# A change to a kernel

A Trainium2 kernel in raw Bass. Each change is traced through the code before it is run; then its result is given, and at the end why.

## The kernel

This version passes the check below. Parts that the changes do not touch are left out, as marked.

~~~python
from contextlib import ExitStack
import concourse.bass as bass
import numpy as np
from concourse import mybir
F32 = mybir.dt.float32
F32R = mybir.dt.float32r
I32 = mybir.dt.int32
U8 = mybir.dt.uint8
ALU = mybir.AluOpType
ACT = mybir.ActivationFunctionType
AX_X = mybir.AxisListType.X
P = 128
BANK = 512
B, S, H = 32, 32, 512
TOK = B * S
TT = TOK // P
BT = P // S
KC = H // P
# ... lines 19 to 22 left out
D, HQ, HK = 128, 32, 8
REP = HQ // HK
QW = REP * D
WE = QW + 2 * D
QK = QW + D
PAGES, PS, NPP = 64, 32, 16
L = NPP * PS
KEYS = L + S
NCH = L // P
PPT = P // PS
QS = REP * S
PG = NPP + 1
# ... lines 35 to 39 left out
HALF = D // 2
# ... lines 41 to 46 left out
def f32(ap):
    return ap.bitcast(F32)
class Bench:
    def __init__(self, nc, ctx, prefix):
        self.nc, self.ctx, self.prefix = nc, ctx, prefix
    def sb(self, name, shape, dt=F32):
        return self.ctx.enter_context(self.nc.sbuf_tensor(f"{self.prefix}_{name}", shape, dt))
    def psum(self, name, shape):
        return self.ctx.enter_context(self.nc.psum_tensor(f"{self.prefix}_{name}", shape, F32))
    def sem(self, name):
        return self.ctx.enter_context(self.nc.semaphore(f"{self.prefix}_{name}"))
class Region:
    def __init__(self, nc, prefix, first, size):
        self.nc, self.prefix, self.at, self.end = nc, prefix, first, first + size
    def sb(self, name, shape, dt=F32):
        size = -(-4 * int(np.prod(shape[1:])) // 32) * 32
        assert self.at + size <= self.end, (name, self.at + size - self.end)
        tile = self.nc.alloc_sbuf_tensor_at(f"{self.prefix}_{name}", shape, dt, offset=self.at)
        self.at += size
        return tile
def three_pass(pe, out, w_hi, w_lo, x_hi, x_lo, first, last):
# ... lines 68 to 79 stand in the diff
        fetched = [w1n] + [Region(nc, "lay", at_w1 + i * 4 * KC * H, 4 * KC * H).sb(f"fetched{i}", [P, KC, H]) for i in range(2)]
        RING = len(fetched)
        w1_hi, w1_lo = w1[:, 0], w1[:, 1]
        at_a = nc.sbuf_base
# ... lines 84 to 86 left out
        after_a = Region(nc, "lay", at_a, nc.sbuf_base - at_a)
        low_t = after_a.sb("low_t", [P, TT, P])
        bw_t = after_a.sb("bw_t", [P, H])
        bw_n = m.sb("bw_n", [R, H])
        lab_i = m.sb("lab_i", [P, B], I32)
# ... lines 92 to 97 stand in the diff
        X_PARTS = 4
        W0_TILES = {"dve": range(0, TT // 2), "act": range(TT // 2, TT)}
        w2a = m.sb("w2a", [P, 2, BT, H])
        spare = spare_a[:, 0:2 * H], spare_b[:, 0:2 * H]
        picked = [[w2a[:, r, b] for b in range(BT)] for r in range(2)]
# ... lines 103 to 109 stand in the diff
        pos = m.sb("pos", [P, TT])
# ... lines 111 to 117 stand in the diff
        w0_zero = m.sem("w0_zero")
        pads_zero = m.sem("pads_zero")
# ... lines 120 to 129 left out
        split_lo = m.sem("split_lo")
# ... lines 131 to 144 left out
        rope_no = m.sem("rope_no")
        prep = m.sem("prep")
# ... lines 147 to 152 stand in the diff
        for t in range(TT):
            uses += ([("L0", t + 1)] if t + 1 < TT else []) + [("x1T", t)]
        uses += [("low", t) for t in range(TT)]
        uses += [("lowT", t) for t in range(TT)]
        uses += [("L1", t) for t in range(TT)] + [("x2T", 0)]
        for t in range(TT):
            uses += ([("x2T", t + 1)] if t + 1 < TT else []) + [("L2", t)] + ([("x3T", t - 1)] if t else [])
        uses += [("x3T", TT - 1)]
        pos_of = {u: i for i, u in enumerate(uses)}
        splits = [u for u in uses if u[0] in ("x1T", "x3T")]
        split_no = {u: i + 1 for i, u in enumerate(splits)}
        def drained(u):
            kind, i = u
            if kind in ("L0", "L1", "L2"):
                return x_new, TT * int(kind[1]) + i + 1
            if u in split_no:
                return split_lo, split_no[u]
            return {"low": low_ready, "lowT": lowt_ready, "x2T": x2_turned}[kind], i + 1
# ... lines 171 to 195 left out
        def blocks_of(tiles, state):
            for i, s in enumerate(state):
                t, r = tiles[0] + i // BT, slice(i % BT * S, (i % BT + 1) * S)
                yield i // BT, i % BT == BT - 1, w0[r, t, r], w0_all[r, bass.ds(s, 1), :].rearrange("p a d -> p (a d)")
        with nc.Block() as block:
            @block.sync
            def _(sp):
                sp.dma_start(idx[:, 0, :], inp["itok_B_0_15"].rearrange("(a b) -> a b", a=1)).then_inc(idx_in, 16)
                sp.dma_start(idx[:, 1, :], inp["itok_B_3_7"].rearrange("(a b) -> a b", a=1)).then_inc(idx_in, 16)
                x_rows = inp["x"].rearrange("(t b) c h -> (b c) t h", b=BT)
                for i in range(X_PARTS):
                    part = slice(i * TT // X_PARTS, (i + 1) * TT // X_PARTS)
                    sp.dma_start(x[:, part], x_rows[:, part]).then_inc(x_in[i], 16)
                sp.dma_start(a_n[:], inp["lora_a_t"].rearrange("(k p) r -> p k r", p=P)).then_inc(a_in, 16)
                sp.dma_start(lab_i[:], inp["itok_B_0_2"].partition_broadcast(P)).then_inc(lab_in, 16)
                sp.dma_start(bw_n[:], inp["lora_b_t"]).then_inc(bw_in, 16)
# ... lines 212 to 218 stand in the diff
                sp.wait_ge(idx_in, 32)
                adapter = adapters(mybir.EngineType.SP, FETCHED)
                sp.wait_ge(tables_made, 8)
                fetch(0)
                sp.wait_ge(written, pos_of[("L1", TT - 1)] + 1)
                fetch(1)
                fetch(2)
                for t in range(TT):
                    sp.wait_ge(x_new, 2 * TT + t + 1)
# ... lines 228 to 235 stand in the diff
                g.memset(w0, 0.0).then_inc(w0_zero, 1)
                g.memset(ident[:], 0.0).then_inc(ident_made, 1)
                pool.wait_ge(ident_made, 1)
                g.affine_select(out=ident[:], in_=ident[:], compare_op=ALU.not_equal, fill=1.0, base=0,
# ... lines 240 to 247 left out
                g.tensor_tensor(a_lo[:], a_n[:], f32(a_hi[:]), ALU.subtract).then_inc(a_split, 1)
                pool.wait_ge(written, pos_of[("low", TT - 1)] + 1)
# ... lines 250 to 255 left out
                lo, hi = slice(0, HALF), slice(HALF, D)
                def table(i, half, values, weights):
                    w = weights.rearrange("p (a d) -> p a d", a=1).broadcast_to([P, TT, HALF])
                    g.tensor_tensor(tabs[:, i, :, half], values, w, ALU.mult).then_inc(tables_made, 1)
# ... lines 260 to 265 left out
            def _(pe):
                def end(u, ins):
                    ins.then_inc(written, 1)
                pe.wait_ge(ident_made, 2)
                for n, u in enumerate(uses):
                    kind, i = u
                    bank = ps[n % 8]
                    if n >= 8:
                        pe.wait_ge(*drained(uses[n - 8]))
# ... lines 275 to 280 left out
                    elif kind in ("x1T", "x2T", "x3T"):
                        pe.wait_ge(x_new, TT * (int(kind[1]) - 1) + i + 1)
# ... lines 283 to 285 left out
                    elif kind == "low":
                        if i == 0:
                            pe.wait_ge(a_split, 2)
                        pe.wait_ge(split_lo, split_no[("x1T", i)])
                        tok = slice(i * P, (i + 1) * P)
# ... lines 291 to 297 left out
                    elif kind == "L1":
                        pe.wait_ge(split_lo, split_no[("x1T", i)])
# ... lines 300 to 302 left out
                        tok = slice(i * P, (i + 1) * P)
                        for k in range(KC):
                            three_pass(pe, bank[:], xT_hi[:, k, tok], xT_lo[:, k, tok], w1_hi[:, k, :], w1_lo[:, k, :],
                                       k == 0, False)
                        end(u, pe.matmul(bank[:], low_t[:, i, :], bw_t[:], start=False, stop=True))
                    elif kind == "L2":
                        pe.wait_ge(x2_turned, i + 1)
                        pe.wait_ge(w2_fetched[i % RING], (i // RING + 1) * 16)
                        for k in range(KC):
# ... lines 312 to 314 left out
                            for b in range(BT):
                                r = slice(b * S, (b + 1) * S)
                                t = pe.matmul(bank[r, :], x2t[i % 2][:, k, r], weights_of(i, b, k), start=(k == 0), stop=(k == KC - 1))
# ... lines 318 to 323 stand in the diff
                act.wait_ge(idx_in, 32)
                state = states(mybir.EngineType.Activation, W0_TILES["act"])
                act.wait_ge(w0_zero, 1)
                act.wait_ge(w0_all_in, 16)
                for t, last, block_of_w0, weights in blocks_of(W0_TILES["act"], state):
                    placed = act.activation(block_of_w0, weights, ACT.Copy)
                    if last:
                        placed.then_inc(w0_placed["act"], 1)
                def pick(g):
                    t, k = divmod(g, KC)
                    if g >= SLOTS:
# ... lines 335 to 340 stand in the diff
                        act.wait_ge(written, i + 1)
                        if kind == "x3T" and j == 0:
                            act.wait_ge(written, pos_of[("L1", TT - 1)] + 1)
                        act.activation(xT_hi[:, :, j * P:(j + 1) * P], bank[:].rearrange("p (k t) -> p k t", k=KC),
                                       ACT.Copy).then_inc(split_hi, 1)
                    elif kind == "low" and j < KC:
                        if j == 0:
                            act.wait_ge(w1_in, 16)
                        act.activation(w1_hi[:, j, :], w1n[:, j, :], ACT.Copy).then_inc(w1_hi_done, 1)
                    elif kind == "low" and j == KC:
                        act.wait_ge(w1_lo_done, KC)
                        act.dma_start(inv[:], inp["rope_inv_freq"].partition_broadcast(P)).then_inc(rope_in, 16)
                        act.dma_start(len_i[:], inp["itok_B_207_1644"].partition_broadcast(P)).then_inc(rope_in, 16)
                        act.dma_start(nw[:, 0, :], inp["L3_cond_q_norm_w"].partition_broadcast(P)).then_inc(rope_in, 16)
                        act.dma_start(nw[:, 1, :], inp["L3_cond_k_norm_w"].partition_broadcast(P)).then_inc(rope_in, 16)
                    elif kind == "L1" and j == 0:
# ... lines 357 to 363 left out
                    elif kind == "x2T":
                        act.wait_ge(written, i + 1)
                        if j == 0:
                            act.wait_ge(lowt_ready, TT)
                        if j >= 2:
                            act.wait_ge(written, pos_of[("L2", j - 2)] + 1)
                        act.activation(x2t[j % 2], bank[:].rearrange("p (k t) -> p k t", k=KC), ACT.Copy).then_inc(x2_turned, 1)
# ... lines 371 to 376 stand in the diff
                n = [0]
                def link(ins):
# ... lines 379 to 381 left out
                def labels():
                    dve.wait_ge(lab_in, 16)
                    for b in range(BT):
                        r = slice(b * S, (b + 1) * S)
                        t = v.tensor_copy(lab[r, :], lab_i[r, :].rearrange("p (t b) -> p t b", b=BT)[:, :, b])
                    t.then_inc(lab_ready, 1)
                def angles():
# ... lines 389 to 392 left out
                    for b in range(BT):
                        r = slice(b * S, (b + 1) * S)
                        link(v.tensor_copy(pos[r, :], len_i[r, :].rearrange("p (t b) -> p t b", b=BT)[:, :, b]))
                    link(v.tensor_scalar(pos[:], pos[:], base[:, 0:1], None, ALU.add))
                    for t in range(TT):
                        v.tensor_scalar(angle[:, t, :], inv[:], pos[:, t:t + 1], None, ALU.mult)
# ... lines 399 to 401 left out
                def reduce(k, quarter, phase):
# ... lines 403 to 405 left out
                    link(v.tensor_scalar(turns, turns, MAGIC, None, ALU.subtract))
# ... lines 407 to 410 left out
                def pick(g):
                    t, k = divmod(g, KC)
                    if g >= SLOTS:
# ... lines 414 to 419 stand in the diff
                dve.wait_ge(w0_all_in, 16)
                for t, last, block_of_w0, weights in blocks_of(W0_TILES["dve"], state):
                    placed = v.tensor_copy(block_of_w0, weights)
                    if last:
                        placed.then_inc(w0_placed["dve"], 1)
                for i, u in enumerate(uses):
                    bank, kind, j = ps[i % 8], *u
# ... lines 427 to 436 left out
                    if kind == "L2" and j + 1 < TT:
                        for g in range(j * KC + SLOTS, (j + 1) * KC + SLOTS - 1):
# ... lines 439 to 444 stand in the diff
                            dve.wait_ge(x_in[j // (TT // X_PARTS)], 16)
                        if int(kind[1]):
                            dve.wait_ge(x_new, TT * int(kind[1]))
# ... lines 448 to 453 stand in the diff
                        v.tensor_tensor(xT_lo[:, :, t], bank[:].rearrange("p (k t) -> p k t", k=KC), f32(xT_hi[:, :, t]),
                                        ALU.subtract).then_inc(split_lo, 1)
                    elif kind == "low":
                        if j < KC:
                            dve.wait_ge(w1_hi_done, j + 1)
                            v.tensor_tensor(w1_lo[:, j, :], w1n[:, j, :], f32(w1_hi[:, j, :]), ALU.subtract).then_inc(w1_lo_done, 1)
                        dve.wait_ge(written, i + 1)
# ... lines 461 to 471 left out
                    elif kind == "lowT":
                        dve.wait_ge(written, i + 1)
# ... lines 474 to 485 left out
def load_value_page(eng, inp, tile, j, offset, sem):
    r = slice(j % PPT * PS, (j % PPT + 1) * PS)
    eng.dma_start(tile[r, j // PPT, :].bitcast(U8), page_at(inp["L3_cond_v_cache"], offset, PS)).then_inc(sem, 16)
def load_head(eng, inp, c, tile, sem):
    src = inp["wqkv_t"][bass.ds(c, 1)].rearrange("a (k p) e -> p (a k) e", p=P)
    eng.dma_start(tile, src).then_inc(sem, 16)
SL = 8
WO = 2 * 4 * (HQ // SL) * H
# ... lines 494 to 500 stand in the diff
    AHEAD = 4
# ... lines 502 to 505 left out
    with ExitStack() as ctx:
# ... lines 507 to 511 left out
        TABS = 4 * 4 * TT * D
        WT = 2 * 4 * KC * WE
        at_x, at_tabs = first, first + 2 * ROWS
        at_w1, at_w0 = at_tabs + TABS, at_tabs + TABS + WT
        at_wn1 = at_w0 + WT
# ... lines 517 to 526 stand in the diff
        tb = [work.sb(f"tb{i}", [P, QK]) for i in range(2)]
        qn = [work.sb(f"qn{i}", [P, QK]) for i in range(2)]
# ... lines 529 to 535 left out
        free = Region(nc, "att", at_free, first + size - at_free)
        kT = [kT0, free.sb("kT1", [P, PG, HK, PS])]
        q = [q0, free.sb("q1", [P, HK, QS])]
# ... lines 539 to 541 left out
        lens = free.sb("lens", [P, B])
# ... lines 543 to 560 left out
        inv = after_x.sb("inv", [P, B * HK])
# ... lines 562 to 567 left out
        WG = 2
# ... lines 569 to 575 left out
        o_n.append(by_batch(q0[:].rearrange("p h q -> p (h q)")))
        inv_rows.append(by_batch(q[1][:].rearrange("p h q -> p (h q)")))
        x3 = [q0[:].rearrange("p h q -> p (h q)")[:, i * H:(i + 1) * H] for i in range(2)]
        after_kT1 = Region(nc, "out", at_free, 4 * PG * HK * PS)
# ... lines 580 to 585 left out
        raw = [at_x, at_x + GROUP_BYTES, at_room_b, at_room_b + GROUP_BYTES, at_prob, at_wn1, at_masks, at_w1]
        wo = [Region(nc, "out", a, GROUP_BYTES).sb(f"wo{i}", [P, CS, H]) for i, a in enumerate(raw)]
        places = [at_w1 - GROUP_BYTES] + [at_work + i * GROUP_BYTES for i in range(3)]
        places += [raw[0], raw[1], at_w0, at_w0 + GROUP_BYTES]
        places += [raw[2], raw[3], at_w1 + GROUP_BYTES, at_w0 + 2 * GROUP_BYTES]
        places += [raw[4], raw[5], at_prob + GROUP_BYTES, at_prob + 2 * GROUP_BYTES]
        RAW_OF_PLACE = {4: 0, 5: 1, 8: 2, 9: 3, 12: 4, 13: 5}
# ... lines 593 to 606 stand in the diff
        q_squared = m.sem("q_squared")
        squared = m.sem("squared")
# ... lines 609 to 612 left out
        normed = m.sem("normed")
        pool_step = m.sem("pool_step")
# ... lines 615 to 621 stand in the diff
        k_in = [m.sem(f"k_in{i}") for i in range(2)]
        q_in = [m.sem(f"q_in{i}") for i in range(2)]
# ... lines 624 to 631 left out
        padded = m.sem("padded")
# ... lines 633 to 666 left out
        P_UNROLL = 2 * TT
# ... lines 668 to 675 left out
        def loop(eng, body):
            last = HK // 2 - 1
# ... lines 678 to 713 left out
        def load_keys(eng, b, slot, pages):
            load_new_keys(eng, q_d, k_d, b, q[slot], kT[slot], q_in[slot], k_in[slot])
            for j, page in enumerate(pages):
# ... lines 717 to 727 left out
        with nc.Block() as block:
            @block.sync
# ... lines 730 to 744 stand in the diff
                        for i in range(NPP - ACT_PAGES):
                            load_value_page(sp, inp, vc[1], i, pages1[i], v_in[1])
                    sp.wait_ge(q_staged, n + 3)
                    tile = slice(t * BT, (t + 1) * BT)
# ... lines 749 to 769 left out
                for slot in range(2):
                    sp.sem_inc(o_stored[slot], 16)
# ... lines 772 to 801 left out
                def load_x3(t, s):
                    sp.dma_start(x3[s], x3_d[bass.ds(t, 1)].rearrange("a p h -> (a p) h")).then_inc(x3_in[s], 16)
# ... lines 804 to 811 left out
                sp.wait_ge(q_split, (B - 1) * HK)
                sp.wait_ge(k_split, (B - 1) * HK)
# ... lines 814 to 818 left out
                sp.wait_ge(q_split, B * HK)
                load_inv(0, 2)
                store_o(B - 2)
                sp.wait_ge(valued, (B - 1) * HK)
                load_wo(sp, inp, 2, wo[2], wo_in[2])
                load_wo(sp, inp, 3, wo[3], wo_in[3])
                sp.wait_ge(new_turned, B * HK // GROUP)
                load_wo(sp, inp, 4, wo[4], wo_in[4])
                sp.wait_ge(scored, B * HK)
                load_wo(sp, inp, 5, wo[5], wo_in[5])
                sp.wait_ge(o_lo_done, 1)
                sp.sem_inc(o_in[0], 16)
                sp.sem_inc(inv_in[0], 16)
# ... lines 832 to 836 left out
                sp.wait_ge(exped, B * HK)
                load_wo(sp, inp, 6, wo[6], wo_in[6])
                sp.wait_ge(valued, B * HK)
# ... lines 840 to 869 left out
                for slot in range(2):
                    sp.wait_ge(o_stored[slot], (B // 2 + 1) * 16)
# ... lines 872 to 880 left out
            def _(pool):
# ... lines 882 to 889 left out
                def body(it, j, tail):
                    n, s = it * P_UNROLL + j, j % 2
                    last = tail and j == P_UNROLL - 1
# ... lines 893 to 907 left out
                def split(j, n):
                    pool.wait_ge(k_hi_done, n + 1)
                    g.tensor_tensor(k_lo[j % SPLITS][:], kT[j // HK % 2][:, :, j % HK, :], f32(k_hi[j % SPLITS][:]),
                                    ALU.subtract).then_inc(k_split, 1)
                pool.wait_ge(k_split_first, BY_DVE)
                pool.sem_inc(k_split, BY_DVE)
# ... lines 914 to 927 left out
                def split_w_lo(c):
                    s = c * WG // CS
                    pool.wait_ge(w_hi, c + 1)
                    g.tensor_tensor(wo_lo[c][:], wo[s][:, c * WG % CS:c * WG % CS + WG, :], f32(wo_hi[c][:]), ALU.subtract).then_inc(w_lo_pool, 1)
# ... lines 932 to 939 left out
            def _(pe):
# ... lines 941 to 957 left out
                def turn_new(j, group, bank):
                    pe.wait_ge(gathered, group + 1)
                    pe.transpose(bank[:, 0:P], pn[j // GROUP % 2][:].rearrange("p h t -> p (h t)"), ident[:]).then_inc(new_turned, 1)
                def turn_inv(half, bank):
                    pe.wait_ge(inverted, (half + 1) * B // 2 + 1)
                    pe.transpose(bank[:, P:2 * P], inv[:, half * P:(half + 1) * P], ident[:]).then_inc(inv_turned, 1)
# ... lines 964 to 967 left out
                def values(j, n):
                    s, h = j // HK % 2, j % HK
                    cols = slice(h * D, (h + 1) * D)
                    o = o_of(j // GROUP)[:, j % GROUP // PAIR, j % PAIR, :]
                    pe.wait_ge(kept, n + 1)
                    for c in range(NCH):
                        pe.matmul(o, vc[s][:, c, cols], pT[j % 2][:, c, :], start=(c == 0 and j % PAIR == 0), stop=False)
                def new_values(j, group):
                    s, g = j // HK % 2, j // GROUP % 2
                    pe.wait_ge(new_kept, group + 1)
                    for half in range(GROUP // PAIR):
                        r, heads = slice(half * PAIR * S, (half + 1) * PAIR * S), slice(half * PAIR, (half + 1) * PAIR)
# ... lines 980 to 982 left out
                def multiply(j):
                    t, slot = j % TT, j // TT % 2
                    tok = slice(t * P, (t + 1) * P)
                    for out, cols in ((pps[j % 2][:, 0:QW], slice(0, QW)), (pps[j % 2][:, QW:WE], slice(QW, WE))):
                        for k in range(KC):
# ... lines 988 to 1002 stand in the diff
                    if not (tail and j >= P_UNROLL - 2):
                        pe.wait_ge(roped, n + 1)
                        pe.wait_ge(v_staged, n + 1)
                        if t == TT - 2:
                            pe.wait_ge(w_lo_done, (c + 2) * KC)
                        multiply(j + 2)
                    if tail and j == P_UNROLL - 3:
                        pe.wait_ge(padded, 3)
# ... lines 1011 to 1025 left out
                    for h in range(REP + 1):
                        o = ppt[:, h * P:(h + 1) * P]
                        last = pe.transpose(o, qn[j % 2][:, h * P:(h + 1) * P], ident[:])
                    last.then_inc(p_turned, 1)
# ... lines 1030 to 1070 left out
                def output(it, i, tail):
# ... lines 1072 to 1077 left out
                    for c in range(CQ):
                        w = q * CQ + c
                        last = three_pass(pe, py[t], o_hi[i % 2][:, c, :], o_lo[i % 2][:, c, :], wo_hi[w // WG][:, w % WG, :],
                                          wo_lo[w // WG][:, w % WG, :], w == 0, w == CH - 1)
                    last.then_inc(unit_done, 1)
# ... lines 1083 to 1088 left out
            def _(dve):
                v = nc.vector
                for a in (first_ps, *ps):
                    v.memset(a[:, 1, KB:KA], 0.0).then_inc(padded, 1)
                v.tensor_copy(lens[:], len_i[:]).then_inc(lens_ready, 1)
# ... lines 1094 to 1102 left out
                def split_q_hi(g, it, group):
# ... lines 1104 to 1107 left out
                    src, hi, lo = q_part(g, it)
                    v.tensor_copy(hi[:], src).then_inc(q_hi_done, 1)
                def split_q_lo(g, it, group):
                    dve.wait_ge(q_hi_done, group + 1)
                    src, hi, lo = q_part(g, it)
                    v.tensor_tensor(lo[:], src, f32(hi[:]), ALU.subtract).then_inc(q_split, GROUP)
                def minimum(j, n, b):
# ... lines 1115 to 1119 left out
                    dve.sem_inc(may_reduce, 1)
# ... lines 1121 to 1124 left out
                def invert(j, n, b):
                    s = j // HK % 2
                    dve.wait_ge(exped, n + 1)
                    v.reciprocal(inv[:, bass.ds(b * HK, HK)], total[s][:]).then_inc(inverted, 1)
                def keep(j, n):
                    dve.wait_ge(turned, n + 1)
                    v.tensor_copy(pT[j % 2][:], pt[bank_of(j)][:].rearrange("p (c q) -> p c q", c=NCH)).then_inc(kept, 1)
                def split_k_lo(n):
                    dve.wait_ge(k_hi_done, n + 1)
                    v.tensor_tensor(k_lo[n % SPLITS][:], kT[0][:, :, n, :], f32(k_hi[n % SPLITS][:]), ALU.subtract).then_inc(k_split_first, 1)
                def split_lo(k, slot, done):
                    dve.wait_ge(w_hi_done, done)
                    v.tensor_tensor(wt_lo[slot][:, k, :], wn[slot][:, k, :], f32(wt_hi[slot][:, k, :]),
                                    ALU.subtract).then_inc(w_lo_done, 1)
# ... lines 1139 to 1144 left out
                    for slot in range(2):
                        make_mask(slot, slot)
# ... lines 1147 to 1154 stand in the diff
                    t, s = j % TT, j % 2
                    dve.wait_ge(mm_done, n + 1)
                    if not isinstance(n, int) or n >= 2:
                        dve.wait_ge(normed, n - 1)
                    q = pps[s][:, 0:QW].rearrange("p (h d) -> p h d", h=REP)
                    a = ta[s][:, 0:QW].rearrange("p (h d) -> p h d", h=REP)
                    b = tb[s][:, 0:QW].rearrange("p (h d) -> p h d", h=REP)
                    lo, hi = slice(0, HALF), slice(HALF, D)
                    k = pps[s][:, QW:QK]
                    v.tensor_tensor(ta[s][:, QW:QK], k, ck[:, t, :], ALU.mult)
                    v.tensor_tensor(tb[s][:, QW:QW + HALF], k[:, hi], sn_k[:, t, lo], ALU.mult)
                    v.tensor_tensor(tb[s][:, QW + HALF:QK], k[:, lo], sn_k[:, t, hi], ALU.mult).then_inc(k_roped, 1)
                    dve.wait_ge(q_squared, n + 1)
                    v.tensor_tensor(a, q, cq[:, t:t + 1, :].broadcast_to([P, REP, D]), ALU.mult)
                    v.tensor_tensor(b[:, :, lo], q[:, :, hi], sn_q[:, t:t + 1, lo].broadcast_to([P, REP, HALF]), ALU.mult)
                    v.tensor_tensor(b[:, :, hi], q[:, :, lo], sn_q[:, t:t + 1, hi].broadcast_to([P, REP, HALF]), ALU.mult).then_inc(roped, 1)
# ... lines 1171 to 1206 left out
                def split_w_lo(c):
                    s = c * WG // CS
                    dve.wait_ge(w_hi, c + 1)
                    v.tensor_tensor(wo_lo[c][:], wo[s][:, c * WG % CS:c * WG % CS + WG, :], f32(wo_hi[c][:]), ALU.subtract).then_inc(w_lo, 1)
# ... lines 1211 to 1216 left out
                def output(it, i, peeled):
# ... lines 1218 to 1221 left out
                    hi = f32(o_hi[i % 2][:]).rearrange("p c (b t) -> p c b t", b=BT)
                    v.tensor_tensor(dst, src, hi, ALU.subtract).then_inc(o_lo_done, 1)
# ... lines 1224 to 1253 left out
                for j in range(UNROLL):
                    unit(B // 2 - 1, j, True)
# ... lines 1256 to 1269 left out
            def _(act):
                act.sem_inc(q_staged, 2)
# ... lines 1272 to 1280 stand in the diff
                        act.wait_ge(new_turned, group)
                    if h == 0 and (not isinstance(b, int) or b >= 2):
# ... lines 1283 to 1286 left out
                def keep_new(j, group):
                    act.wait_ge(zeroed, 2)
                    act.wait_ge(new_turned, group + 2)
                    for h in range(GROUP):
                        r = slice(h * S, (h + 1) * S)
                        a = act.activation(pnT[j // GROUP % 2][r, h, :], pt[new_bank_of(j)][r, 0:P], ACT.Copy)
                    a.then_inc(new_kept, 1)
                def keep_inv(half, j):
                    act.wait_ge(inv_turned, half + 1)
                    act.activation(invT[:, half, :], pt[new_bank_of(j)][:, P:2 * P], ACT.Copy).then_inc(inv_kept, 1)
# ... lines 1297 to 1299 left out
                def split_k(j, n, it):
# ... lines 1301 to 1304 left out
                    act.activation(k_hi[j % SPLITS][:], kT[j // HK % 2][:, :, j % HK, :], ACT.Copy).then_inc(k_hi_done, 1)
                def v_read(it, j):
                    return units_stored(it, j - 2)
                def squares(it, j, n):
                    act.wait_ge(mm_done, n + 1)
                    if not isinstance(n, int) or n >= 2:
                        act.wait_ge(p_reduced, n - 1)
                    act.activation(sq[j % 2][:, 0:QW], pps[j % 2][:, 0:QW], ACT.Square).then_inc(q_squared, 1)
                    act.wait_ge(k_roped, n + 1)
                    act.activation(sq[j % 2][:, QW:QK], pps[j % 2][:, QW:QK], ACT.Square).then_inc(squared, 1)
                    if not isinstance(n, int) or n >= 4:
                        act.wait_ge(stored[j % 2], v_read(it, j))
                    act.activation(vst[j % 4][:], pps[j % 2][:, QK:WE], ACT.Copy).then_inc(v_staged, 1)
                squares(0, 0, 0)
                squares(0, 1, 1)
                def body(it, j, tail):
                    n, c, t, slot = it * P_UNROLL + j, it * 2 + j // TT, j % TT, j // TT
                    if split_at(t, tail and slot == 1):
                        if t == 0:
                            act.wait_ge(w_in[1 - slot], (it + 1 + slot) * 16)
                        k = SPLIT_AT[t]
                        act.activation(wt_hi[1 - slot][:, k, :], wn[1 - slot][:, k, :], ACT.Copy).then_inc(w_hi_done, 1)
# ... lines 1327 to 1343 left out
                    act.activation(qst[j % 2][:, :, QS:ST], k_src, ACT.Copy).then_inc(q_staged, 1)
# ... lines 1345 to 1352 left out
                def split_w(c):
# ... lines 1354 to 1357 left out
                    if c == 6:
                        act.wait_ge(scored, B * HK)
                    if c == GROUPS - 1:
                        act.wait_ge(inv_stored, 32)
                    act.activation(wo_hi[c][:], wo[s][:, c * WG % CS:c * WG % CS + WG, :], ACT.Copy).then_inc(w_hi, 1)
                def output(it, i):
# ... lines 1364 to 1367 left out
                    if isinstance(u, int) and u == 0:
                        act.wait_ge(k_split, B * HK)
                    src = o_n[o_slot(it, i)].rearrange("p b (c t) -> p c b t", c=CQ)
                    dst = o_hi[i % 2][:].rearrange("p c (b t) -> p c b t", b=BT)
                    act.activation(dst, src, ACT.Copy).then_inc(o_hi_done, 1)
                def unit(it, j, tail):
# ... lines 1374 to 1395 left out
                    if j % GROUP == GROUP - 1:
# ... lines 1397 to 1400 left out
                        for half in range(GROUP // PAIR):
                            h = g % 2 * GROUP + half * PAIR
                            act.activation(ost[j // HK][:, h:h + PAIR, :], o_of(g)[:, half, :, :], ACT.Copy).then_inc(o_staged, 1)
# ... lines 1404 to 1417 left out
def program(nc, inp, out):
    x3_d = nc.dram_tensor("x3_scratch", [TT, P, H], F32).ap()
# ... lines 1420 to 1423 left out
    inv_d = nc.dram_tensor("inv_scratch", [B * HK, P], F32).ap()
    with ExitStack() as ctx:
        m = Bench(nc, ctx, "all")
        ident = m.sb("ident", [P, P])
        room_a = m.sb("room_a", [P, PG * HK * PS])
        at_room_b = nc.sbuf_base
        room_b = m.sb("room_b", [P, NCH * HK * D])
        x = room_a[:, 0:TT * H].rearrange("p (t h) -> p t h", t=TT)
        wn0 = room_b[:, 0:KC * WE].rearrange("p (k e) -> p k e", k=KC)
        kT0 = room_a[:].rearrange("p (j h t) -> p j h t", j=PG, h=HK)
        vc0 = room_b[:].rearrange("p (c x) -> p c x", c=NCH)
        q0 = m.sb("q0", [P, HK, QS])
        table = m.sb("table", [1, B * NPP], I32)
        len_i = m.sb("len_i", [P, B], I32)
        with ExitStack() as early:
            e = Bench(nc, early, "early")
            first = nc.sbuf_base
# ... lines 1441 to 1449 stand in the diff
          "L3_cond_Wo", "L3_cond_q_norm_w", "L3_cond_k_norm_w", "L3_cond_k_cache", "L3_cond_v_cache"]
def inverse_frequencies():
# ... lines 1452 to 1479 left out
~~~

## The check

Each version is built for the chip and then run in the instruction-level simulator with its race detector on. The run must end, and the outputs must be finite and agree with the reference within bounds. A version can fail by a data race, a semaphore race, a deadlock, NaN or inf, wrong values, a read of memory that it has not written, or a refusal by the build. The simulator fills memory that was never written with NaN and refuses most reads of bytes that still belong to an earlier tile.

## Change 1, to the kernel above

~~~diff
--- before.py
+++ after.py
@@ -68,12 +68,11 @@
     pe.matmul(out, w_lo, x_hi, start=first, stop=False)
     pe.matmul(out, w_hi, x_lo, start=False, stop=False)
     return pe.matmul(out, w_hi, x_hi, start=False, stop=last)
-def stage_layers(nc, inp, ident, xT_hi, xT_lo, tabs, len_i, x, spare_a, spare_b, wn0, w_in, x3_d):
+def stage_layers(nc, inp, ident, xT_hi, xT_lo, tabs, len_i, x, spare_a, spare_b, wn, w_in, wt_hi, wt_lo, table, ids_in, pairs, x3_d):
     with ExitStack() as ctx:
         m = Bench(nc, ctx, "lay")
         room = tabs[:].rearrange("p a t d -> p (a t d)")
         w0 = room[:, 3 * TT * P:].rearrange("p (t c) -> p t c", t=TT)
-        idx = m.sb("idx", [1, 2, B], I32)
         w1n = m.sb("w1n", [P, KC, H])
         at_w1 = nc.sbuf_base
         w1 = m.sb("w1", [P, 2, KC, H], F32R)
@@ -92,6 +91,9 @@
         lab = m.sb("lab", [P, TT])
         lab_of = m.sb("lab_of", [P, LR])
         low_own = [m.sb(f"low_own{i}", [P, LR]) for i in range(2)]
+        idx = m.sb("idx", [1, 2, B], I32)
+        inv = m.sb("inv", [P, HALF])
+        assert nc.sbuf_base >= at_a + 2 * 2 * 4 * WE
         low = m.sb("low", [P, TT, P])
         w2t = m.sb("w2t", [P, NE, KC, H])
         SLOTS = 3
@@ -103,7 +105,6 @@
         picked.append([x[:, i * H:(i + 1) * H] for x in spare for i in range(2)])
         w0_all = w2a[:, 0, 0].rearrange("p (s d) -> p s d", s=NS0)
         x2t = [low[:, i * KC:(i + 1) * KC, :] for i in range(2)]
-        inv = m.sb("inv", [P, HALF])
         pos_i = m.sb("pos_i", [P, 1], I32)
         row_i = m.sb("row_i", [P, 1], I32)
         base = m.sb("base", [P, 1])
@@ -111,7 +112,7 @@
         angle = room[:, TT * P + 2 * H:TT * P + 3 * H].rearrange("p (t d) -> p t d", t=TT)
         turns, *trig = (w1n[:, i].rearrange("p (t d) -> p t d", t=TT) for i in range(3))
         nw, nw_neg = (w1n[:, 3, i * 2 * D:(i + 1) * 2 * D].rearrange("p (a d) -> p a d", a=2) for i in range(2))
-        ps = [m.psum(f"ps{i}", [P, BANK]) for i in range(8)]
+        ps = [a[:, i * BANK:(i + 1) * BANK] for a in pairs for i in range(2)]
         written = m.sem("written")
         x_in = [m.sem(f"x_in{i}") for i in range(X_PARTS)]
         bw_in = m.sem("bw_in")
@@ -147,6 +148,8 @@
         reduced = m.sem("reduced")
         trig_done = m.sem("trig_done")
         x3_out = m.sem("x3_out")
+        unit_hi_done = m.sem("unit_hi_done")
+        unit_lo_done = m.sem("unit_lo_done")
         tables_made = m.sem("tables_made")
         w2_fetched = [m.sem(f"w2_fetched{i}") for i in range(RING)]
         uses = [("L0", 0)]
@@ -212,7 +215,7 @@
                 sp.dma_start(w1n[:], inp["w1_t"].rearrange("(k p) o -> p k o", p=P)).then_inc(w1_in, 16)
                 for e in range(NE):
                     sp.dma_start(w2t[:, e], inp["w2_t"][e].rearrange("(k p) o -> p k o", p=P)).then_inc(w2_in, 16)
-                load_head(sp, inp, 0, wn0, w_in)
+                load_head(sp, inp, 0, wn[0], w_in[0])
                 def fetch(t):
                     a = adapter[t]
                     sp.dma_start(fetched[t % RING][:], inp["w2_t"][bass.ds(a, 1)].rearrange("a (k p) o -> p (a k) o", p=P)).then_inc(w2_fetched[t % RING], 16)
@@ -228,8 +231,10 @@
                     if t + RING < TT:
                         fetch(t + RING)
                     sp.dma_start(x3_d[t], x[:, t, :]).then_inc(x3_out, 16)
+                sp.dma_start(table[:], inp["itok_Bx16_0_63"].rearrange("(a b) j -> a (b j)", a=1)).then_inc(ids_in, 16)
+                load_head(sp, inp, 1, wn[1], w_in[1])
                 sp.wait_ge(x3_out, 16 * TT)
-                sp.wait_ge(w_in, 16)
+                sp.wait_ge(w_in[0], 16)
             @block.gpsimd
             def _(pool):
                 g = nc.gpsimd
@@ -318,6 +323,14 @@
                             if k < KC - 1:
                                 t.then_inc(step_used, 1)
                         end(u, t)
+                for n in range(2):
+                    pe.wait_ge(*drained(uses[len(uses) - 8 + n]))
+                pe.wait_ge(split_lo, split_no[("x3T", 0)])
+                for k in range(KC):
+                    pe.wait_ge(unit_lo_done, k + 1)
+                    for out, cols in ((ps[0][:, 0:QW], slice(0, QW)), (ps[1][:, 0:WE - QW], slice(QW, WE))):
+                        three_pass(pe, out, xT_hi[:, k, 0:P], xT_lo[:, k, 0:P], wt_hi[:, k, cols], wt_lo[:, k, cols],
+                                   k == 0, k == KC - 1)
             @block.scalar
             def _(act):
                 act.dma_start(w0_all, inp["w0_t"]).then_inc(w0_all_in, 16)
@@ -335,6 +348,8 @@
                         act.wait_ge(*multiplied(g - SLOTS))
                     for b in share_of(BY_ACT, g):
                         act.activation(picked[g % SLOTS][b], adapter_rows(t, b, k, adapter), ACT.Copy).then_inc(picked_act, 1)
+                def split_hi_of_head(k):
+                    act.activation(wt_hi[:, k, :], wn[0][:, k, :], ACT.Copy).then_inc(unit_hi_done, 1)
                 for i, u in enumerate(uses):
                     bank, kind, j = ps[i % 8], *u
                     if u in split_no:
@@ -371,6 +386,13 @@
                     elif kind == "L2":
                         for g in range(j * KC + SLOTS, min((j + 1) * KC + SLOTS, TT * KC)):
                             pick(g)
+                        if j == TT - 1:
+                            act.wait_ge(w_in[0], 16)
+                            split_hi_of_head(0)
+                            split_hi_of_head(1)
+                            act.wait_ge(written, pos_of[("L2", TT - 1)] + 1)
+                            split_hi_of_head(2)
+                            split_hi_of_head(3)
             @block.vector
             def _(dve):
                 v = nc.vector
@@ -414,6 +436,9 @@
                         dve.wait_ge(*multiplied(g - SLOTS))
                     for b in share_of(BY_DVE, g):
                         v.tensor_copy(picked[g % SLOTS][b], adapter_rows(t, b, k, adapter)).then_inc(picked_dve, 1)
+                def split_lo_of_head(k):
+                    dve.wait_ge(unit_hi_done, k + 1)
+                    v.tensor_tensor(wt_lo[:, k, :], wn[0][:, k, :], f32(wt_hi[:, k, :]), ALU.subtract).then_inc(unit_lo_done, 1)
                 dve.wait_ge(idx_in, 32)
                 state = states(mybir.EngineType.DVE, W0_TILES["dve"])
                 dve.wait_ge(w0_zero, 1)
@@ -439,6 +464,10 @@
                             pick(g)
                     elif kind == "L2":
                         pick(TT * KC - 1)
+                        split_lo_of_head(0)
+                    if u == ("x3T", TT - 1):
+                        split_lo_of_head(2)
+                        split_lo_of_head(3)
                     if kind in ("L0", "L1", "L2"):
                         dve.wait_ge(written, i + 1)
                         if kind == "L0" and j % (TT // X_PARTS) == 0:
@@ -448,6 +477,8 @@
                         v.tensor_tensor(x[:, j, :], x[:, j, :], bank[:], ALU.add).then_inc(x_new, 1)
                     if kind == "L2" and j + 1 < TT:
                         pick((j + 1) * KC + SLOTS - 1)
+                    elif kind == "L2":
+                        split_lo_of_head(1)
                     if u in split_no:
                         dve.wait_ge(split_hi, split_no[u])
                         t = slice(j * P, (j + 1) * P)
@@ -494,7 +525,7 @@
 def load_wo(eng, inp, s, tile, sem):
     w = HQ * D // SL
     eng.dma_start(tile[:], inp["wo_t"][s * w:(s + 1) * w].rearrange("(c p) o -> p c o", p=P)).then_inc(sem, 16)
-def stage_project_attend_output(nc, inp, ident, xT_hi, xT_lo, tabs, wn0, w_in0, table, len_i, q0, kT0, vc0, first, size, at_room_b,
+def stage_project_attend_output(nc, inp, ident, xT_hi, xT_lo, tabs, wn, w_in, wt_hi0, wt_lo0, table, ids_in, pairs, len_i, q0, kT0, vc0, first, size, at_room_b,
                          room_a, room_b, q_d, k_d, v_d, o_d, inv_d, x3_d, out_d):
     GROUP = 4
     UNROLL = 2 * HK
@@ -517,10 +548,8 @@
         at_work = at_wn1 + WT // 2
         WORK = 4 * 2 * 4 * QK + 2 * 4 * BT * ST + 4 * 4 * D + 8 * 32
         at_free = at_work + WORK
-        w1_at, w0_at = (Region(nc, "prj", a, WT) for a in (at_w1, at_w0))
-        wn = [wn0, Region(nc, "prj", at_wn1, WT // 2).sb("wn1", [P, KC, WE])]
-        wt_hi = [r.sb(f"wt_hi{i}", [P, KC, WE], F32R) for i, r in enumerate((w0_at, w1_at))]
-        wt_lo = [r.sb(f"wt_lo{i}", [P, KC, WE], F32R) for i, r in enumerate((w0_at, w1_at))]
+        w1_at = Region(nc, "prj", at_w1, WT)
+        wt_hi, wt_lo = ([first_head, w1_at.sb(f"wt_{part}1", [P, KC, WE], F32R)] for part, first_head in (("hi", wt_hi0), ("lo", wt_lo0)))
         work = Region(nc, "prj", at_work, WORK)
         sq = [work.sb(f"sq{i}", [P, QK]) for i in range(2)]
         ta = [work.sb(f"ta{i}", [P, QK]) for i in range(2)]
@@ -593,14 +622,12 @@
         places = [Region(nc, "out", a, GROUP_BYTES) for a in places]
         wo_hi = [r.sb(f"wo_hi{g}", [P, WG, H], F32R) for g, r in enumerate(places)]
         wo_lo = [r.sb(f"wo_lo{g}", [P, WG, H], F32R) for g, r in enumerate(places)]
-        pair = [m.psum(f"pair{i}", [P, 2 * BANK]) for i in range(3)]
+        pair, pt_pair = pairs[0:3], pairs[3]
         pps, ppt = pair[0:2], pair[2]
-        pt_pair = m.psum("pt", [P, 2 * BANK])
         first_ps, *ps = (a[:].rearrange("p (a k) -> p a k", a=2) for a in (pt_pair, *pair[0:2]))
         pt = [pt_pair[:, i * BANK:(i + 1) * BANK] for i in range(2)]
         py = [pair[i][:, 0:BANK] for i in range(2)]
         po = pair[2][:].rearrange("p (a g h q) -> p a g h q", a=GROUP // PAIR, g=2, h=PAIR)
-        w_in = [w_in0, m.sem("w_in1")]
         w_hi_done = m.sem("w_hi_done")
         w_lo_done = m.sem("w_lo_done")
         mm_done = m.sem("mm_done")
@@ -615,7 +642,6 @@
         last_added = m.sem("last_added")
         p_turned = m.sem("p_turned")
         q_staged = m.sem("q_staged")
-        ids_in = m.sem("ids_in")
         offsets_made = m.sem("offsets_made")
         stored = [m.sem(f"stored{i}") for i in range(2)]
         lens_ready = m.sem("lens_ready")
@@ -730,15 +756,13 @@
             def _(sp):
                 for s in range(2):
                     sp.sem_inc(stored[s], STORED_AT_FIRST)
-                sp.dma_start(table[:], inp["itok_Bx16_0_63"].rearrange("(a b) j -> a (b j)", a=1)).then_inc(ids_in, 16)
-                load_head(sp, inp, 1, wn[1][:], w_in[1])
                 sp.wait_ge(offsets_made, 1)
                 def body(it, j, tail):
                     n, c, t, slot = it * P_UNROLL + j, it * 2 + j // TT, j % TT, j // TT
                     if t == 0 and not tail:
                         sp.wait_ge(w_hi_done, (c + 1) * KC)
                         sp.wait_ge(w_lo_done, (c + 1) * KC)
-                        load_head(sp, inp, c + 2, wn[slot][:], w_in[slot])
+                        load_head(sp, inp, c + 2, wn[slot], w_in[slot])
                     last_head = tail and slot == 1
                     if last_head and t == TT - 2:
                         sp.wait_ge(mm_done, UNITS)
@@ -988,15 +1012,8 @@
                             last = three_pass(pe, out, xT_hi[:, k, tok], xT_lo[:, k, tok], wt_hi[slot][:, k, cols],
                                               wt_lo[slot][:, k, cols], k == 0, k == KC - 1)
                     last.then_inc(mm_done, 1)
-                def multiply_first():
-                    tok = slice(0, P)
-                    for k in range(KC):
-                        pe.wait_ge(w_lo_done, k + 1)
-                        for out, cols in ((pps[0][:, 0:QW], slice(0, QW)), (pps[0][:, QW:WE], slice(QW, WE))):
-                            last = three_pass(pe, out, xT_hi[:, k, tok], xT_lo[:, k, tok], wt_hi[0][:, k, cols],
-                                              wt_lo[0][:, k, cols], k == 0, k == KC - 1)
-                    last.then_inc(mm_done, 1)
-                multiply_first()
+                pe.sem_inc(mm_done, 1)
+                pe.wait_ge(padded, 3)
                 multiply(1)
                 def body(it, j, tail):
                     n, c, t, slot = it * P_UNROLL + j, it * 2 + j // TT, j % TT, j // TT
@@ -1147,8 +1164,7 @@
                 def first_queries(group):
                     split_q_hi(group, 0, group)
                     split_q_lo(group, 0, group)
-                for k in range(KC):
-                    split_lo(k, 0, k + 1)
+                dve.sem_inc(w_lo_done, KC)
                 dve.wait_ge(ids_in, 16)
                 v.tensor_scalar(table[:], table[:], float(PAGE_BYTES), None, ALU.mult).then_inc(offsets_made, 1)
                 def rope(j, n):
@@ -1272,9 +1288,7 @@
                 act.sem_inc(o_staged, 2)
                 act.sem_inc(new_turned, 1)
                 act.sem_inc(inverted, 1)
-                act.wait_ge(w_in[0], 16)
-                for k in range(KC):
-                    act.activation(wt_hi[0][:, k, :], wn[0][:, k, :], ACT.Copy).then_inc(w_hi_done, 1)
+                act.sem_inc(w_hi_done, KC)
                 def exps(j, n, b, group):
                     s, h = j // HK % 2, j % HK
                     if j % GROUP == 0 and (not isinstance(group, int) or group >= 2):
@@ -1441,9 +1455,15 @@
             xT_hi = e.sb("xT_hi", [P, KC, TOK], F32R)
             xT_lo = e.sb("xT_lo", [P, KC, TOK], F32R)
             tabs = e.sb("tabs", [P, 4, TT, D])
-            w_in = e.sem("w_in")
-            stage_layers(nc, inp, ident, xT_hi, xT_lo, tabs, len_i, x, q0[:].rearrange("p h q -> p (h q)"), room_b[:, KC * WE:], wn0, w_in, x3_d)
-            stage_project_attend_output(nc, inp, ident, xT_hi, xT_lo, tabs, wn0, w_in, table, len_i, q0, kT0, vc0, first, nc.sbuf_usable_end - first, at_room_b,
+            w_in = [e.sem(f"w_in{i}") for i in range(2)]
+            ids_in = e.sem("ids_in")
+            pairs = [e.psum(f"pair{i}", [P, 2 * BANK]) for i in range(4)]
+            at_wt0 = nc.sbuf_base + 2 * 4 * KC * WE
+            wt0 = Region(nc, "early", at_wt0, 2 * 4 * KC * WE).sb("wt0", [P, KC, 2, WE], F32R)
+            wt_hi, wt_lo = wt0[:, :, 0, :], wt0[:, :, 1, :]
+            wn = [wn0, Region(nc, "early", at_wt0 + 2 * 4 * KC * WE, 4 * KC * WE).sb("wn1", [P, KC, WE])[:]]
+            stage_layers(nc, inp, ident, xT_hi, xT_lo, tabs, len_i, x, q0[:].rearrange("p h q -> p (h q)"), room_b[:, KC * WE:], wn, w_in, wt_hi, wt_lo, table, ids_in, pairs, x3_d)
+            stage_project_attend_output(nc, inp, ident, xT_hi, xT_lo, tabs, wn, w_in, wt_hi, wt_lo, table, ids_in, pairs, len_i, q0, kT0, vc0, first, nc.sbuf_usable_end - first, at_room_b,
                                  room_a, room_b, q_d, k_d, v_d, o_d, inv_d, x3_d, out.rearrange("(t b) s h -> t (b s) h", b=BT))
 INPUTS = ["x", "itok_B_0_15", "itok_B_0_2", "itok_B_3_7", "itok_Bx16_0_63", "itok_B_207_1644", "L0_cond_weights",
           "L1_cond_W", "L1_cond_lora_A", "L1_cond_lora_B_w", "L2_cond_weight", "L3_cond_Wq", "L3_cond_Wk", "L3_cond_Wv",
~~~

### Trace

1. Diff inventory, in order.
 - `stage_layers` takes `wn`, `wt_hi`, `wt_lo`, `table`, `ids_in`, `pairs`; `idx` leaves the front.
 - `idx` and `inv` go before `low`, with an assert on `sbuf_base`.
 - `ps` becomes eight halves of four shared PSUM pairs; new semaphores `unit_hi_done`, `unit_lo_done`.
 - SP loads head 0 into `wn[0]`, then `table` and head 1 after the x3 loop.
 - PE computes unit 0 of head 0 into `ps[0]`, `ps[1]` after the last use.
 - ACT and DVE split head 0 around `("L2", 7)` and `("x3T", 7)`.
 - Stage two drops `multiply_first`, the first splits, the two SP loads and their waits; `sem_inc` calls replace the counts; PE adds `wait_ge(padded, 3)`.
 - `program` allocates `w_in`, `ids_in`, `pairs`, `wt0`, `wn1`.

2. Addresses. QW = 4·128 = 512, WE = 768, KC = 4. WT = 2·4·4·768 = 24576. Take O = `nc.sbuf_base` after `tabs`; stage two names it `at_w1`, if ROWS is one xT tensor (its line is left out). `at_wt0` = O+24576 = `at_w0`; `wn1` = O+49152 = `at_wn1`. Both Regions fit exactly (24576 and 12288 bytes). Later reuse through `places` sees the same ranges as before.

3. What lies under `wt0` in the layers? `w1n` is 8192 bytes and `w1` 16384, so `at_a` = O+24576, equal to `at_wt0` now that `idx` is gone. The layout `[P, KC, 2, WE]` gives 6144 bytes per k: k = 0, 1 cover `at_a`+0..12288, k = 2, 3 cover 12288..24576. The assert demands that `low` start at or above `at_a`+12288.

4. Does the assert hold? Printed items: `bw_n` 2048, `lab_i` 128, `lab` 32, `lab_of` and `low_own` 12·LR, `idx` 256, `inv` 256: 2720+12·LR. The rest is left-out lines 84 to 86, at least 6144 because `low_t` (4096) and `bw_t` (2048) must fit over it. The lower bound is 8864+12·LR, below 12288, so about 3 KB must come from the unseen lines or LR. With `a_n`, `a_hi`, `a_lo` alone and a small LR it would fall short. The sizes are not printed, so no refusal can be established; this remains the main doubt.

5. ACT writing k = 0, 1 at `("L2", 7)`. `uses` has 64 entries; the tail is 56 L2-5, 57 x3T-4, 58 x2T-7, 59 L2-6, 60 x3T-5, 61 L2-7, 62 x3T-6, 63 x3T-7. ACT has already waited `written` ≥ 61 for x3T-5, so L1 matmuls on `low_t` and `bw_t` are complete, and the `a_*`, `lab*`, `low_own` consumers precede them by the chain. `idx`: SP reads its registers before its fetches, whose `w2_fetched` PE waits for; ACT and DVE have read it before their first pick. `inv` is read by DVE in `angles`; tables built from it gate `fetch(0)` through `tables_made`, hence L2. These old readers are closed.

6. k = 2, 3 overwrite `low` (home of `x2t`) and the start of `w2t`. ACT waits `written` ≥ `pos_of[("L2", 7)] + 1` = 62. PE has then finished `x2t[1]`, and had to receive all picks, so `w2t` reads by ACT and DVE have finished too. DVE low parts wait `unit_hi_done` 3 and 4.

7. Can the split orders cycle? At L2-7 ACT does `pick(31)`, which needs multiplied step 28, then `w_in[0]`, loaded unconditionally early, then hi 0 and 1. DVE does `pick(31)`, then waits `unit_hi_done` 1. Both picks precede the new waits, so PE can finish L2-7. DVE adds, gives `x_new` 24, waits for 2. ACT passes 62 and does hi 2, 3 before x3T-6. DVE waits for 3, 4 only at x3T-7. No ring of waits.

8. PE head unit. Entries 56 and 57 sit in banks 0 and 1. The waits are `x_new` ≥ 22 and `split_lo` ≥ 13. A low split itself waits `split_hi`, so ACT's read of bank 1 is over as well. `xT` columns 0:128 need `split_lo` 9, present. Each k waits `unit_lo_done` k+1, and hi precedes lo. Outputs are 512 and 256 columns, each in one bank, start at k = 0 per bank: the Trainium skill (PSUM) says `first_mm` clears one bank × quadrants, so the two interleaved groups do not disturb each other.

9. Does the result survive to stage two? `pps[0]` is `pair[0]`, the same banks. DVE memsets `a[:, 1, KB:KA]` on `pair[0]`, bank 1. V occupies 0:256 of that bank. KEYS = 544 split over two banks as 17 pages suggests 288+256, thus KB:KA = 256:288, clear of V; the definitions are left out. Previously this memset preceded `multiply_first` through `w_lo_done`; now it follows it, so disjointness is what protects V.

10. Bank conflict on that memset? ACT's `squares` first reads bank 0 only (QW = 512) and reads bank 1 after `k_roped`, a later DVE increment. PE's `multiply(1)` writes `pair[1]`, also memset; `pe.wait_ge(padded, 3)` orders it. Banks stay separate.

11. Removed waits and counts. `mm_done` gets 1 from PE, `w_hi_done` and `w_lo_done` get 4 each from their usual engines. The data was made in the previous Block, whose end separates the stages. ACT then expects `w_in[1]` 16 for c = 1 and head 2 brings `w_in[0]` to 32: unchanged totals.

12. SP moves. `wn1` covers `at_a`+24576..36864, inside old `w2t` or `w2a`. It is issued after `x_new` ≥ 24, when L2-7 and all picks are complete. `table` has no layer user; DVE still waits `ids_in` 16. Slices of `wt0` and `wn[1]` are access patterns, and the uses index or bitcast them accordingly; `wn[slot]` without `[:]` matches. PSUM is 4 pairs = 8 banks, allocated once.

13. Forecast: the riskiest access is ACT's write of `wt_hi` k = 2, 3 over `low` and `w2t`, closed by `act.wait_ge(written, pos_of[("L2", TT - 1)] + 1)`. The assert's sum and KB rest on unseen lines. No printed line produces a failure, so a pass is the more likely result, with a build refusal at the assert as the main alternative.

Verdict before the run: it passes the check (chance of passing: 77 in 100).

### Result

The version passed the check. It also gave the right result on a Trainium2 chip.

## Why change 1 passed

A near version read memory that it had not written, or went out of bounds:

~~~text
RuntimeError: Attempt to read data for psum tensor pa_pair0 (id: 9) accessed memory that's potentially conflicting with
  - lay_ps0 (line 55, 
~~~

From that version to this one (the hunks that bear on the fault; 2 others are left out):

~~~diff
--- before.py
+++ after.py
@@ -113,5 +113,5 @@
         turns, *trig = (w1n[:, i].rearrange("p (t d) -> p t d", t=TT) for i in range(3))
         nw, nw_neg = (w1n[:, 3, i * 2 * D:(i + 1) * 2 * D].rearrange("p (a d) -> p a d", a=2) for i in range(2))
-        ps = [m.psum(f"ps{i}", [P, BANK]) for i in range(8)]
+        ps = [a[:, i * BANK:(i + 1) * BANK] for a in pairs for i in range(2)]
         written = m.sem("written")
         x_in = [m.sem(f"x_in{i}") for i in range(X_PARTS)]
@@ -623,7 +623,6 @@
         wo_hi = [r.sb(f"wo_hi{g}", [P, WG, H], F32R) for g, r in enumerate(places)]
         wo_lo = [r.sb(f"wo_lo{g}", [P, WG, H], F32R) for g, r in enumerate(places)]
-        pair = [m.psum(f"pair{i}", [P, 2 * BANK]) for i in range(3)]
+        pair, pt_pair = pairs[0:3], pairs[3]
         pps, ppt = pair[0:2], pair[2]
-        pt_pair = m.psum("pt", [P, 2 * BANK])
         first_ps, *ps = (a[:].rearrange("p (a k) -> p a k", a=2) for a in (pt_pair, *pair[0:2]))
         pt = [pt_pair[:, i * BANK:(i + 1) * BANK] for i in range(2)]
@@ -1015,4 +1014,5 @@
                     last.then_inc(mm_done, 1)
                 pe.sem_inc(mm_done, 1)
+                pe.wait_ge(padded, 3)
                 multiply(1)
                 def body(it, j, tail):
@@ -1458,10 +1458,11 @@
             w_in = [e.sem(f"w_in{i}") for i in range(2)]
             ids_in = e.sem("ids_in")
+            pairs = [e.psum(f"pair{i}", [P, 2 * BANK]) for i in range(4)]
             at_wt0 = nc.sbuf_base + 2 * 4 * KC * WE
             wt0 = Region(nc, "early", at_wt0, 2 * 4 * KC * WE).sb("wt0", [P, KC, 2, WE], F32R)
             wt_hi, wt_lo = wt0[:, :, 0, :], wt0[:, :, 1, :]
             wn = [wn0, Region(nc, "early", at_wt0 + 2 * 4 * KC * WE, 4 * KC * WE).sb("wn1", [P, KC, WE])[:]]
-            stage_layers(nc, inp, ident, xT_hi, xT_lo, tabs, len_i, x, q0[:].rearrange("p h q -> p (h q)"), room_b[:, KC * WE:], wn, w_in, wt_hi, wt_lo, table, ids_in, x3_d)
-            stage_project_attend_output(nc, inp, ident, xT_hi, xT_lo, tabs, wn, w_in, wt_hi, wt_lo, table, ids_in, len_i, q0, kT0, vc0, first, nc.sbuf_usable_end - first, at_room_b,
+            stage_layers(nc, inp, ident, xT_hi, xT_lo, tabs, len_i, x, q0[:].rearrange("p h q -> p (h q)"), room_b[:, KC * WE:], wn, w_in, wt_hi, wt_lo, table, ids_in, pairs, x3_d)
+            stage_project_attend_output(nc, inp, ident, xT_hi, xT_lo, tabs, wn, w_in, wt_hi, wt_lo, table, ids_in, pairs, len_i, q0, kT0, vc0, first, nc.sbuf_usable_end - first, at_room_b,
                                  room_a, room_b, q_d, k_d, v_d, o_d, inv_d, x3_d, out.rearrange("(t b) s h -> t (b s) h", b=BT))
 INPUTS = ["x", "itok_B_0_15", "itok_B_0_2", "itok_B_3_7", "itok_Bx16_0_63", "itok_B_207_1644", "L0_cond_weights",
~~~

The passing version now computes the first projection unit in one stage and reads it in the next. PE writes it through `three_pass` into `ps[0][:, 0:QW]` and `ps[1][:, 0:WE - QW]` inside `stage_layers`. ACT and DVE read it as `pps[0]` in the next stage.

The deciding line is `pairs = [e.psum(f"pair{i}", [P, 2 * BANK]) for i in range(4)]`, in the outer `early` scope. `ps = [a[:, i * BANK:(i + 1) * BANK] for a in pairs for i in range(2)]` and `pair, pt_pair = pairs[0:3], pairs[3]` then name the same tensors, so the result is read under the tensor that wrote it.

The near version allocated `ps{i}` in one stage and `pair{i}` again in the other. Its message says a read of `pa_pair0` met memory still belonging to `lay_ps0`. The rule comes from the check's description and the message: most reads of bytes that still belong to an earlier tensor are refused. Whether the chip would have read the right bytes there was not run.

The passing version also adds `pe.wait_ge(padded, 3)` before `multiply(1)`. It puts the three DVE memsets, the one on `pair[1]` included, before PE writes that pair. The Trainium skill's PSUM page says two engines on one bank and quadrant collide. The near version's message does not concern this wait, and that race was not run by itself.

The trace in hindsight. The forecast was right. Steps 9 and 12 touch the deciding fact ("the same banks", "allocated once"), but neither says that the read needs the same tensor as the write. Step 13 ranks the write over `low` and `w2t` as riskiest instead. Step 10 closes the memset on `pair[1]` with the right wait.

One claim is false: step 9 says that V occupies 0:256 of bank 1. By `k = pps[s][:, QW:QK]` and `pps[j % 2][:, QK:WE]`, K takes 0:128 and V takes 128:256; the range that must stay clear is still 0:256, so the step's conclusion does not change. The tail of `uses`, 62, 22, 13 and 9, the addresses and 2720+12·LR recount correctly. Step 4's "it would fall short" rests on the unprinted LR and lines 84 to 86; the built kernel shows the assert held. Step 9's KB:KA = 256:288 is a guess; the pass shows K and V survived. Step 12's "inside old w2t or w2a" rests on unprinted sizes.

To carry over. When a change makes a PSUM result cross from one stage to the next, check that both stages reach it through one allocation that outlives both, and that initialising writes by another engine to those banks are ordered before the next matmul there.
